# A change to a kernel

A Trainium2 kernel in raw Bass. Each change is traced through the code before it is run; then its result is given, and at the end why.

## The inputs

From the reference program:

~~~python
kernel_name = 'mk_macaron_d1_jaxref_r4_4f53df'
_drawn_inputs = setup_inputs
def setup_inputs(seed: int=0):
    np.random.seed(seed)
    _w = jnp.asarray
    def _L0_attn_setup():
        import jax, jax.numpy as jnp
        import numpy as np
        B, S, D, H, R = (8, 256, 256, 8, 32)
        DH = D // H
        def _lowrank(xh, U, V, b):
            t = jnp.einsum('bshd,hrd->bshr', xh, V)
            return jnp.einsum('bshr,hdr->bshd', t, U) + b
        key = jax.random.key(seed)
        ks = jax.random.split(key, 10)
        p = lambda k, shape: jax.random.normal(k, shape, dtype=jnp.float32) * 0.02
        return {'x': jax.random.normal(ks[0], (B, S, D), dtype=jnp.float32), 'Uq': p(ks[1], (H, DH, R)), 'Vq': p(ks[2], (H, R, DH)), 'bq': p(ks[3], (H, DH)), 'Uk': p(ks[4], (H, DH, R)), 'Vk': p(ks[5], (H, R, DH)), 'bk': p(ks[6], (H, DH)), 'Uv': p(ks[7], (H, DH, R)), 'Vv': p(ks[8], (H, R, DH)), 'bv': p(ks[9], (H, DH))}
    _L0_attn_in = _L0_attn_setup()
    def _L0_ffn_setup():
        import math
        import jax, jax.numpy as jnp
        import numpy as np
        B, T, D = (4, 1024, 256)
        H = 16
        HD = D // H
        CAP = int(1024 * 0.125)
        DFF = int(D * 4 * 2 / 3)
        EPS = 1e-06
        def rmsnorm(x, g):
            return x * jax.lax.rsqrt(jnp.mean(x * x, axis=-1, keepdims=True) + EPS) * g
        key = jax.random.key(seed)
        ks = jax.random.split(key, 9)
        s = lambda k, shape: jax.random.normal(k, shape, jnp.float32) * 0.02
        return {'x': jax.random.normal(ks[0], (B, T, D), jnp.float32), 'w_router': s(ks[1], (D,)), 'W_qkv': s(ks[2], (3 * D, D)), 'W_out': s(ks[3], (D, D)), 'g1': jnp.ones((D,), jnp.float32), 'g2': jnp.ones((D,), jnp.float32), 'W1': s(ks[4], (DFF, D)), 'W2': s(ks[5], (DFF, D)), 'W3': s(ks[6], (D, DFF))}
    _L0_ffn_in = _L0_ffn_setup()
    _d = {'L0_attn_x': _L0_attn_in['x'], 'L0_attn_Uq': _L0_attn_in['Uq'], 'L0_attn_Vq': _L0_attn_in['Vq'], 'L0_attn_bq': _L0_attn_in['bq'], 'L0_attn_Uk': _L0_attn_in['Uk'], 'L0_attn_Vk': _L0_attn_in['Vk'], 'L0_attn_bk': _L0_attn_in['bk'], 'L0_attn_Uv': _L0_attn_in['Uv'], 'L0_attn_Vv': _L0_attn_in['Vv'], 'L0_attn_bv': _L0_attn_in['bv'], 'L0_ffn_w_router': _L0_ffn_in['w_router'], 'L0_ffn_W_qkv': _L0_ffn_in['W_qkv'], 'L0_ffn_W_out': _L0_ffn_in['W_out'], 'L0_ffn_g1': _L0_ffn_in['g1'], 'L0_ffn_g2': _L0_ffn_in['g2'], 'L0_ffn_W1': _L0_ffn_in['W1'], 'L0_ffn_W2': _L0_ffn_in['W2'], 'L0_ffn_W3': _L0_ffn_in['W3']}
    _x0 = _d['L0_attn_x']
    _d['L0_attn_x'] = jax.random.normal(jax.random.fold_in(jax.random.key(seed), 1), (8, 2048, 256), dtype=_x0.dtype)
    del _x0
    return _d
def setup_inputs(seed=0):
    import zlib
    import numpy as np
    out = dict(_drawn_inputs(seed))
    spreads = {'L0_ffn_g1': (1.0, 0.6), 'L0_ffn_g2': (1.0, 0.6)}
    factors = {'L0_attn_Uq': 8.0,
     'L0_attn_Vq': 8.0,
     'L0_attn_bq': 8.0,
     'L0_attn_Uk': 8.0,
     'L0_attn_Vk': 8.0,
     'L0_attn_Uv': 8.0,
     'L0_attn_Vv': 8.0,
     'L0_attn_bv': 4.111,
     'L0_ffn_w_router': 8.0,
     'L0_ffn_W_qkv': 8.0,
     'L0_ffn_W_out': 8.0,
     'L0_ffn_W1': 8.0,
     'L0_ffn_W2': 8.0,
     'L0_ffn_W3': 8.0}
    for name, (base, spread) in spreads.items():
        noise = np.random.default_rng([zlib.crc32(name.encode()), seed]).standard_normal(out[name].shape)
        drawn = base * np.exp(spread * noise) if base else spread * noise
        out[name] = jnp.asarray(drawn.astype(out[name].dtype))
    for name, factor in factors.items():
        out[name] = (out[name] * factor).astype(out[name].dtype)
    return out
~~~

## The kernel

This version passes the check below. Parts that the changes do not touch are left out, as marked.

~~~python
from contextlib import ExitStack, contextmanager
import concourse.bass as bass
from concourse import mybir
P = 128
F32 = mybir.dt.float32
F32R = mybir.dt.float32r
U32 = mybir.dt.uint32
I32 = mybir.dt.int32
ALU = mybir.AluOpType
ACT = mybir.ActivationFunctionType
AX = mybir.AxisListType
B, S, D = 8, 2048, 256
T = S // P
H, DH = 8, 32
HG = P // DH
NG = H // HG
CAP = 128
# ... lines 18 to 21 left out
LN_EPS = 1e-5
RMS_EPS = 1e-6
LOWEST = -3.0e38
class Chain:
    def __init__(self, engine, semaphore, base=0):
        self.engine, self.semaphore, self.base, self.n = engine, semaphore, base, 0
    def step(self, instruction):
        self.n += 1
        instruction.then_inc(self.semaphore, 1)
        self.engine.wait_ge(self.semaphore, self.base + self.n)
        return instruction
# ... lines 33 to 38 left out
def score_pass(nc, tag, x, add, w_router, y, scores):
    adding = add is not None
    with ExitStack() as ctx:
        used = ctx.enter_context(cleared_semaphores(nc))
        def sb(name, shape, dt=F32):
            return ctx.enter_context(nc.sbuf_tensor(f"{tag}_{name}", shape, dt))
        def sem(name):
            handle = nc.alloc_semaphore(f"{tag}_{name}")
            used.append(handle)
            return handle
        xb = sb("x", [P, 2, T, D])
        ab = sb("add", [P, 2, T, D]) if adding else None
# ... lines 51 to 54 left out
        stats = sb("stats", [P, 2, T, 6])
        sm = sb("small", [P, 2, 12, T])
# ... lines 57 to 59 left out
        ident = sb("ident", [P, P])
        pt = ctx.enter_context(nc.psum_tensor(f"{tag}_pt", [P, P], F32))
        w_in = sem("w_in")
        x_in = [sem(f"x_in{i}") for i in range(2)]
        a_in = [sem(f"a_in{i}") for i in range(2)]
        added = sem("added")
        dve_own = sem("dve_own")
        var_ready = sem("var_ready")
        std_ready = sem("std_ready")
        affine_ready = sem("affine_ready")
        products_done = sem("products_done")
        stats_done = sem("stats_done")
# ... lines 72 to 80 left out
        def _(sp):
            sp.dma_start(w[:], w_router.partition_broadcast(P)).then_inc(w_in, 16)
            def load(i, k):
                b = 2 * i + k
                src = x[bass.ds(b * S, S), :].rearrange("(t p) d -> p t d", p=P)
                sp.dma_start(xb[:, k], src).then_inc(x_in[k], 16)
# ... lines 87 to 97 left out
        def _(pool):
# ... lines 99 to 102 left out
            if adding:
                with pool.Fori(0, B // 2) as i:
                    for k in range(2):
                        pool.wait_ge(x_in[k], i * 16 + 16)
# ... lines 107 to 112 left out
        def _(dve):
# ... lines 114 to 116 left out
            with dve.Fori(0, B // 2) as i:
                own = Chain(dve, dve_own, i * 28 + 1)
                for k in range(2):
                    if not adding:
                        dve.wait_ge(x_in[k], i * 16 + 16)
                    v = [sm[:, k, n, :] for n in range(12)]
                    for t in range(T):
                        if adding and t % 4 == 0:
                            dve.wait_ge(added, i * 8 + 4 * k + t // 4 + 1)
                        nc.vector.bn_stats(stats[:, k, t, :], xb[:, k, t, :]).then_inc(stats_done, 1)
                        if t >= 4:
                            dve.wait_ge(products_done, (i * 2 + k) * T + t - 3)
                        nc.vector.tensor_tensor_reduce(out=junk[:, t % 4, :], in0=xb[:, k, t, :], in1=w[:], scale=1.0,
                                                       scalar=0.0, op0=ALU.mult, op1=ALU.add,
                                                       accum_out=v[11][:, t:t + 1]).then_inc(products_done, 1)
                    dve.wait_ge(stats_done, (i * 2 + k + 1) * T)
                    dve.wait_ge(products_done, (i * 2 + k + 1) * T)
                    me, m2e, mo, m2o = (stats[:, k, :, n] for n in (1, 2, 4, 5))
# ... lines 135 to 139 left out
                    nc.vector.tensor_tensor(v[5], v[3], v[4], ALU.add).then_inc(var_ready, 1)
                    dve.wait_ge(std_ready, i * 2 + k + 1)
# ... lines 142 to 148 left out
                    nc.vector.tensor_scalar(v[1], v[10], -0.5, None, ALU.mult).then_inc(affine_ready, 1)
                    own.step(nc.vector.tensor_tensor(v[2], v[11], v[9], ALU.mult))
                    own.step(nc.vector.tensor_scalar(v[3], v[10], wsum[:], None, ALU.mult))
                    nc.vector.tensor_tensor(sall[:, bass.ds(i * 2 + k, 1), :].rearrange("p a t -> p (a t)"),
                                            v[2], v[3], ALU.subtract).then_inc(scores_done, 1)
        @block.scalar
        def _(act):
            with act.Fori(0, B // 2) as i:
                for k in range(2):
                    act.wait_ge(var_ready, i * 2 + k + 1)
                    nc.scalar.activation(sm[:, k, 6, :], sm[:, k, 5, :], ACT.Sqrt).then_inc(std_ready, 1)
                    act.wait_ge(affine_ready, i * 2 + k + 1)
                    act.wait_ge(y_out[k], i * 16)
                    for t in range(T):
                        last = nc.scalar.activation(yb[:, k, t, :], xb[:, k, t, :], ACT.Identity,
                                                    scale=sm[:, k, 0, t:t + 1], bias=sm[:, k, 1, t:t + 1])
# ... lines 165 to 176 left out
        def _(pe):
            pe.wait_ge(id_ready, 2)
            pe.wait_ge(scores_done, B)
            nc.tensor.transpose(pt[:], sall[:].rearrange("p b t -> p (b t)"), ident[:]).then_inc(transposed, 1)
def pick_tokens(nc, tag, scores, picked):
    with ExitStack() as ctx:
        used = ctx.enter_context(cleared_semaphores(nc))
        def sb(name, shape, dt=F32):
            return ctx.enter_context(nc.sbuf_tensor(f"{tag}_{name}", shape, dt))
        def sem(name):
            handle = nc.alloc_semaphore(f"{tag}_{name}")
            used.append(handle)
            return handle
        sc = sb("sc", [B, S])
        top = sb("top", [B, CAP])
        index = sb("index", [B, CAP], U32)
        indexf = sb("indexf", [B, CAP])
        ones = sb("ones", [B, B])
        ident = sb("ident", [B, B])
# ... lines 196 to 199 left out
        own_done = sem("own")
# ... lines 201 to 209 left out
        def _(pool):
# ... lines 211 to 213 left out
            nc.gpsimd.affine_select(out=ident[:], in_=ones[:], compare_op=ALU.is_equal, fill=0.0, base=0,
# ... lines 215 to 217 left out
        def _(dve):
            own = Chain(dve, own_done)
            dve.wait_ge(loaded, 16)
            for r in range(CAP // 8):
                eight = slice(8 * r, 8 * r + 8)
                own.step(nc.vector.max(top[:, eight], sc[:]))
                own.step(nc.vector.max_index(index[:, eight], top[:, eight], sc[:]))
                if r < CAP // 8 - 1:
                    own.step(nc.vector.match_replace(sc[:], top[:, eight], sc[:], LOWEST))
            nc.vector.tensor_copy(indexf[:], index[:]).then_inc(indices_done, 1)
            dve.wait_ge(transposed, 1)
            dve.wait_ge(consts, 4)
            nc.vector.tensor_tensor(picked, pt[:], first_row[:], ALU.add).then_inc(picked_done, 1)
            dve.wait_ge(picked_done, 1)
        @block.tensor
        def _(pe):
            pe.wait_ge(consts, 4)
            pe.wait_ge(indices_done, 1)
            nc.tensor.transpose(pt[:], indexf[:], ident[:]).then_inc(transposed, 1)
def routed_ffn(nc, tag, x, add, picked, w_qkvT, w_outT, g1, g2, w1T, w2T, w3T, y):
    adding = add is not None
    NB = 4
    ROUNDS = B // NB
    NC = D // P
# ... lines 242 to 245 left out
    with ExitStack() as ctx:
        used = ctx.enter_context(cleared_semaphores(nc))
        def sb(name, shape, dt=F32):
            return ctx.enter_context(nc.sbuf_tensor(f"{tag}_{name}", shape, dt))
        def sem(name):
            handle = nc.alloc_semaphore(f"{tag}_{name}")
            used.append(handle)
            return handle
        wqkv = sb("wqkv", [P, NC, 3 * D])
        wout = sb("wout", [P, NC, D])
        w1 = sb("w1", [P, NC, DFF])
        w2 = sb("w2", [P, NC, DFF])
        w3 = sb("w3", [P, DFF_TILES, D])
        gain = sb("gain", [P, 2, NC])
        ones = sb("ones", [P, P])
        zeros = sb("zeros", [P, P])
        ident = sb("ident", [P, P])
        causal = sb("causal", [P, P])
# ... lines 264 to 276 stand in the diff
        kspread = sb("kspread", [P, NB, NC, GH, P])
        att = sb("att", [P, NB, FH, P])
# ... lines 279 to 281 left out
        odd = sb("odd", [P, 2, NC, P])
        oT = sb("oT", [P, NC, NB, P])
        xr = sb("xr", [P, NB, D])
# ... lines 285 to 289 left out
        proc = sb("proc", [P, NB, D])
        row = sb("row", [P, NB, D])
        ps = ctx.enter_context(nc.psum_tensor(f"{tag}_ps", [P, 8, 512], F32))
# ... lines 293 to 299 stand in the diff
        std_ready = sem("std_ready")
        rstd_ready = sem("rstd_ready")
        ms_ready = sem("ms_ready")
        rms_ready = sem("rms_ready")
        scale_ready = sem("scale_ready")
        xh_done = sem("xh_done")
        hn_done = sem("hn_done")
# ... lines 307 to 309 left out
        v_done = sem("v_done")
# ... lines 311 to 327 left out
        ms2_ready = sem("ms2_ready")
        std2_ready = sem("std2_ready")
        r2_ready = sem("r2_ready")
# ... lines 331 to 336 left out
        gated_turned = sem("gated_turned")
        gatedT_done = sem("gatedT_done")
# ... lines 339 to 346 stand in the diff
        BANK_S = 0
        BANK_PT = 4
        BANK_O = 6
        BANK_W = 0
# ... lines 351 to 355 left out
        def _(sp):
            sp.dma_start(wqkv[:], w_qkvT.rearrange("(c p) n -> p c n", p=P)).then_inc(weights_in, 16)
# ... lines 358 to 368 left out
        def _(pool):
            own = Chain(pool, consts)
            own.step(nc.gpsimd.memset(ones[:], 1.0))
            own.step(nc.gpsimd.memset(zeros[:], 0.0))
            nc.gpsimd.affine_select(out=ident[:], in_=ones[:], compare_op=ALU.is_equal, fill=0.0, base=0,
# ... lines 374 to 376 left out
            nc.gpsimd.affine_select(out=head_half[:], in_=ones[:, 0:GH], compare_op=ALU.is_ge, fill=0.0, base=0,
                                    pattern=[[-FD, GH]], channel_multiplier=1).then_inc(consts, 1)
# ... lines 379 to 405 stand in the diff
                        att[:, s, DVE_HEADS:FH], att[:, s, DVE_HEADS:FH],
                        rowsum[:, s, DVE_HEADS:FH].unsqueeze(2).to_broadcast([P, FH - DVE_HEADS, P]),
# ... lines 408 to 419 stand in the diff
            own = Chain(dve, dve_own)
# ... lines 421 to 462 stand in the diff
                            dve.wait_ge(qk_done, i + 1)
                        last = nc.vector.tensor_tensor(
                            kspread[:, s, g],
# ... lines 466 to 472 stand in the diff
                        causal[:].unsqueeze(1).to_broadcast([P, FH, P]), ALU.add).then_inc(masked_done, 1)
# ... lines 474 to 480 stand in the diff
                    nc.vector.tensor_tensor(
# ... lines 482 to 487 stand in the diff
                    own.step(nc.vector.tensor_scalar(odd[:, s % 2], o[:, 1], parity[:, 1:2], None, ALU.mult))
                    nc.vector.scalar_tensor_tensor(oT[:, :, s, :], o[:, 0], parity[:, 0:1], odd[:, s % 2],
# ... lines 490 to 505 stand in the diff
                    own.step(nc.vector.scalar_tensor_tensor(
                        act1[:, s % 2].rearrange("p (n f) -> p n f", n=2), sig[:, s % 2].rearrange("p (n f) -> p n f", n=2),
                        1.0, ps[:, u:u + 2, 0:DFF_HALF], ALU.add, ALU.mult))
                    if s >= 2:
                        dve.wait_ge(gated_turned, at(s - 2))
                    nc.vector.scalar_tensor_tensor(
                        gated[:, s % 2].rearrange("p (n f) -> p n f", n=2), act1[:, s % 2].rearrange("p (n f) -> p n f", n=2),
                        0.5, ps[:, u + 2:u + 4, 0:DFF_HALF], ALU.mult, ALU.mult).then_inc(gated_done, 1)
                def final_row(s):
# ... lines 515 to 521 stand in the diff
                for s in range(NB):
# ... lines 523 to 547 stand in the diff
                                         scale=gain[:, 0, g:g + 1]).then_inc(hT_done, 1)
                act.wait_ge(qk_done, i + 1)
                for g in range(NC):
                    nc.scalar.copy(qT[:, g].rearrange("p s t -> p (s t)"), ps[:, BANK_Q + g, :]).then_inc(qT_copied, 1)
                act.wait_ge(v_done, i + 1)
                nc.scalar.copy(v[:].rearrange("p (b s) d -> p b (s d)", b=2),
                               ps[:, BANK_V:BANK_V + 2, :]).then_inc(v_copied, 1)
                for s in range(NB):
                    act.wait_ge(max_done, at(s))
                    for h in range(FH):
                        last = nc.scalar.activation(att[:, s, h], att[:, s, h], ACT.Exp, scale=ATT_SCALE,
                                                    bias=rowmax[:, s, h:h + 1], accum_out=rowsum[:, s, h:h + 1])
                    last.then_inc(exp_done, 1)
                for s in range(NB):
                    for half in range(2):
                        act.wait_ge(probs_turned, (i * NB + s) * 2 + half + 1)
                        if s >= 2 and half == 0:
                            act.wait_ge(pv_done, at(s - 2))
# ... lines 566 to 575 stand in the diff
                    nc.scalar.activation(hT[:, g].rearrange("p s t -> p (s t)"), ps[:, BANK_H2 + g, :], ACT.Copy,
                                         scale=gain[:, 1, g:g + 1]).then_inc(h2T_done, 1)
                def tanh(s):
# ... lines 579 to 582 left out
                    nc.scalar.activation(sig[:, s % 2].rearrange("p (n f) -> p n f", n=2), ps[:, u:u + 2, 0:DFF_HALF],
                                         ACT.Tanh, scale=0.5).then_inc(tanh_done, 1)
                def copy_gatedT(s):
# ... lines 586 to 589 left out
                    nc.scalar.copy(gatedT[:, s % 2, 0:4, :].rearrange("p a t -> p (a t)"), ps[:, u, :])
                    nc.scalar.copy(gatedT[:, s % 2, 4, :], ps[:, u + 1, 0:P])
                    nc.scalar.copy(gatedT[0:DFF - 5 * P, s % 2, 5, :], ps[0:DFF - 5 * P, u + 1, P:2 * P]
# ... lines 593 to 597 left out
                    if s + 2 < NB:
                        tanh(s + 2)
        @block.tensor
# ... lines 601 to 623 stand in the diff
                            last = nc.tensor.matmul(ps[:, bank + g, :], wqkv[:, c, which * D + g * P:which * D + (g + 1) * P],
# ... lines 625 to 630 stand in the diff
                    pe.wait_ge(spread_done, at(s))
                    if s >= 1:
                        pe.wait_ge(masked_done, at(s - 1))
                    for h4 in range(FH // 4):
                        g = h4 // 2
                        last = nc.tensor.matmul(ps[:, BANK_S + h4, :], qT[:, g, s, :],
# ... lines 637 to 639 left out
                for s in range(NB):
                    pe.wait_ge(dve_probs_done, at(s))
                    pe.wait_ge(pool_probs_done, at(s))
                    for half in range(2):
                        if s > 0 or half > 0:
                            pe.wait_ge(probsT_copied, (i * NB + s) * 2 + half)
                        for j in range(GH):
                            last = nc.tensor.transpose(ps[:, BANK_PT + j // 4, (j % 4) * P:(j % 4 + 1) * P],
                                                       att[:, s, half * GH + j, :], ident[:])
                        last.then_inc(probs_turned, 1)
                    for half in range(2):
# ... lines 651 to 653 left out
                        for j in (0, 2, 4, 6, 1, 3, 5, 7):
# ... lines 655 to 658 left out
                            last = nc.tensor.matmul(ps[pair * 32:pair * 32 + 32, BANK_O + s % 2, base:base + P],
                                                    v[:, s, ch:ch + 2 * FD], attT[:, s % 2, h, :], start=True, stop=True)
                    last.then_inc(pv_done, 1)
                for s in range(NB):
                    pe.wait_ge(oT_done, at(s))
                    for c in range(NC):
                        last = nc.tensor.matmul(ps[:, BANK_W + s, 0:D], oT[:, c, s, :],
                                                wout[:, c, :], start=(c == 0), stop=(c == NC - 1))
                    last.then_inc(proj_done, 1)
                for s in range(NB):
# ... lines 669 to 675 stand in the diff
                    u = bank_up(s)
                    if s >= 2:
                        pe.wait_ge(row_done, at(s - 2))
                    for w, bank in ((w1, u), (w2, u + 2)):
                        for n in range(2):
                            for c in range(NC):
                                last = nc.tensor.matmul(ps[:, bank + n, 0:DFF_HALF], hT[:, c, s, :],
                                                        w[:, c, n * DFF_HALF:(n + 1) * DFF_HALF], start=(c == 0),
                                                        stop=(c == NC - 1))
                    last.then_inc(up_done, 1)
                def down(s):
                    u = bank_up(s)
                    pe.wait_ge(gated_done, at(s))
                    for f in range(DFF_TILES):
                        m = min(P, DFF - f * P)
                        last = nc.tensor.transpose(ps[0:m, u + f // 4, (f % 4) * P:(f % 4 + 1) * P],
                                                   gated[:, s % 2, f * P:f * P + m], ident[:])
                    last.then_inc(gated_turned, 1)
                    pe.wait_ge(gatedT_done, at(s))
                    for f in range(DFF_TILES):
                        m = min(P, DFF - f * P)
                        last = nc.tensor.matmul(ps[:, u + 2, 0:D], gatedT[0:m, s % 2, f, :], w3[0:m, f, :],
# ... lines 698 to 700 left out
                up(1)
                for s in range(NB):
# ... lines 703 to 709 stand in the diff
        def sb(name, shape, dt=F32):
            return ctx.enter_context(nc.sbuf_tensor(f"{tag}_{name}", shape, dt))
        def sem(name):
            handle = nc.alloc_semaphore(f"{tag}_{name}")
            used.append(handle)
            return handle
# ... lines 716 to 720 left out
        bias = sb("bias", [P, 2, NG])
        vb = sb("vb", [P, D])
        ones = sb("ones", [P, P])
        ident = sb("ident", [P, P])
        xb = sb("x", [P, 2, T, D])
        stats = sb("stats", [P, T, 6])
        sm = sb("small", [P, 8, T])
# ... lines 728 to 739 left out
        x_in = [sem(f"x_in{k}") for k in range(2)]
        stats_done = sem("stats_done")
        dve_own = sem("dve_own")
        var_ready = sem("var_ready")
        std_ready = sem("std_ready")
        affine_ready = sem("affine_ready")
        xh_done = sem("xh_done")
# ... lines 747 to 749 left out
        v_done = sem("v_done")
# ... lines 751 to 760 left out
        def _(pool):
            nc.gpsimd.memset(ones[:], 1.0).then_inc(consts, 1)
            pool.wait_ge(consts, 1)
            nc.gpsimd.affine_select(out=ident[:], in_=ones[:], compare_op=ALU.is_equal, fill=0.0, base=0,
                                    pattern=[[-1, P]], channel_multiplier=1).then_inc(consts, 1)
        @block.sync
        def _(sp):
# ... lines 768 to 773 left out
            for n in range(2):
                sp.dma_start(bias[:, n, :], biases[n]).then_inc(factors_in, 16)
            sp.dma_start(vb[:], v_bias.partition_broadcast(P)).then_inc(factors_in, 16)
            def load(i, k):
                src = x[bass.ds((i * 2 + k) * S, S), :].rearrange("(t p) d -> p t d", p=P)
                sp.dma_start(xb[:, k], src).then_inc(x_in[k], 16)
# ... lines 780 to 803 left out
        def _(dve):
# ... lines 805 to 809 left out
            with dve.Fori(0, B // 2) as i:
                for k in range(2):
# ... lines 812 to 814 left out
                    dve.wait_ge(x_in[k], i * 16 + 16)
                    for t in range(T):
                        nc.vector.bn_stats(stats[:, t, :], xb[:, k, t, :]).then_inc(stats_done, 1)
                    dve.wait_ge(stats_done, (b + 1) * T)
                    dve.wait_ge(xh_done, b * T)
                    me, m2e, mo, m2o = (stats[:, :, n] for n in (1, 2, 4, 5))
# ... lines 821 to 825 left out
                    nc.vector.tensor_tensor(c[3], c[1], c[2], ALU.add).then_inc(var_ready, 1)
                    dve.wait_ge(std_ready, b + 1)
# ... lines 828 to 834 left out
                    for n in range(NQ):
# ... lines 836 to 843 left out
                        for m in range(2 * NG):
                            dve.wait_ge(hi_done, at * 4 + m + 1)
                            nc.vector.scalar_tensor_tensor(
                                lo[:, n % 2, m], pqk[:, m, :], bias[:, m // NG, m % NG:m % NG + 1],
                                hi[:, n % 2, m].bitcast(F32), ALU.add, ALU.subtract).then_inc(lo_done, 1)
                        dve.wait_ge(v_done, at + 1)
# ... lines 850 to 855 left out
        def _(act):
            act.wait_ge(factors_in, FACTORS)
            with act.Fori(0, B // 2) as i:
                for k in range(2):
                    b = i * 2 + k
                    act.wait_ge(var_ready, b + 1)
                    nc.scalar.activation(sm[:, 4, :], sm[:, 3, :], ACT.Sqrt).then_inc(std_ready, 1)
                    act.wait_ge(affine_ready, b + 1)
                    def normal(n):
                        for t in range(n * TQ, (n + 1) * TQ):
                            nc.scalar.activation(xb[:, k, t, :], xb[:, k, t, :], ACT.Identity,
                                                 scale=sm[:, 6, t:t + 1], bias=sm[:, 7, t:t + 1]).then_inc(xh_done, 1)
                    normal(0)
                    for n in range(NQ):
# ... lines 870 to 876 left out
                        for m in range(2 * NG):
                            act.wait_ge(qk_done, at * 4 + m + 1)
                            nc.scalar.activation(hi[:, n % 2, m], pqk[:, m, :], ACT.Identity,
                                                 bias=bias[:, m // NG, m % NG:m % NG + 1]).then_inc(hi_done, 1)
        @block.tensor
        def _(pe):
# ... lines 883 to 891 left out
            with pe.Fori(0, B // 2) as i:
                for k in range(2):
                    b = i * 2 + k
                    def turn(n):
                        for t in range(TQ):
                            if t == 0 or n == 0:
                                pe.wait_ge(xh_done, b * T + n * TQ + TQ)
# ... lines 899 to 903 left out
                    for n in range(NQ):
# ... lines 905 to 918 left out
                        last.then_inc(v_done, 1)
def attend(nc, tag, qk, v_dram, out):
    UQ = 512
    NU = S // UQ
    NC = S // P
# ... lines 924 to 935 left out
        found, first, last = {}, {}, {}
# ... lines 937 to 950 left out
    with ExitStack() as ctx:
        used = ctx.enter_context(cleared_semaphores(nc))
        def sb(name, shape, dt=F32):
            return ctx.enter_context(nc.sbuf_tensor(f"{tag}_{name}", shape, dt))
        def psum(name, shape):
            return ctx.enter_context(nc.psum_tensor(f"{tag}_{name}", shape, F32))
        def sem(name):
            handle = nc.alloc_semaphore(f"{tag}_{name}")
            used.append(handle)
            return handle
# ... lines 961 to 970 left out
        ident = sb("ident", [P, P])
# ... lines 972 to 1007 left out
        def _(sp):
# ... lines 1009 to 1034 left out
            def batch(b, last=False):
                for un in range(BU):
                    if un + 3 < BU or not last:
                        sp.wait_ge(scores, (b * BU + un) * TILES)
                        sp.sem_inc(load_turn, 1)
                        load_q(b + (un + 3) // BU, (un + 3) % BU)
                    if un == NU and not last:
                        sp.wait_ge(pv_done, (b * BU + un) * TILES)
                        sp.sem_inc(load_turn, 1)
# ... lines 1044 to 1046 left out
                if not last:
                    sp.wait_ge(pv_done, (b + 1) * BU * TILES)
                    sp.sem_inc(load_turn, 1)
# ... lines 1050 to 1082 left out
        def _(dve):
# ... lines 1084 to 1100 left out
            def batch(b, first_batch=False, last=False):
                for un in range(BU):
# ... lines 1103 to 1121 left out
                    def normalize(prev, un_close):
                        k = (un_close - 1) % BU
                        dve.wait_ge(rz_done, prev + 1)
                        dve.wait_ge(o_turned, prev + 1)
                        if un_close > 2 or not first_batch:
                            dve.wait_ge(o_out[k % 2], (b * (BU // 2) + (un_close - 1) // 2) * 16)
                        nc.vector.tensor_tensor(
                            o[:, k % 2], ps_misc[:].rearrange("p (t h d) -> p t h d", t=QT, h=HG),
                            rz[:].unsqueeze(3).to_broadcast([P, QT, HG, DH]), ALU.mult).then_inc(o_done, 1)
# ... lines 1131 to 1217 left out
        def _(pe):
# ... lines 1219 to 1227 left out
            def turn_max(unit, h):
                pe.wait_ge(neg_max_done, unit * HG + h + 1)
                nc.tensor.transpose(ps_misc[0:QT, 0:P], neg_max[:, h], ident[:]).then_inc(max_turned, 1)
# ... lines 1231 to 1243 left out
            def batch(b, first_batch=False, last=False):
                for un in range(BU):
# ... lines 1246 to 1248 left out
                    def pv(n, k, j):
# ... lines 1250 to 1253 left out
                        nc.tensor.matmul(ps_acc[h * DH:(h + 1) * DH, :], v[:, k // NU, c, h * DH:(h + 1) * DH],
                                         probs[:, j % RING], start=(c == 0), stop=(c == NC - 1)).then_inc(pv_done, 1)
# ... lines 1256 to 1332 left out
def macaron_block(nc, x, qU, qVt, qb, kU, kVt, kb, vU, vVt, vb, w_router, w_qkvT, w_outT, g1, g2, w1T, w2T, w3T,
# ... lines 1334 to 1340 left out
    with nc.sbuf_tensor("picked", [P, B], U32) as picked:
# ... lines 1342 to 1377 left out
~~~

## The check

Each version is built for the chip and then run in the instruction-level simulator with its race detector on. The run must end, and the outputs must be finite and agree with the reference within bounds. A version can fail by a data race, a semaphore race, a deadlock, NaN or inf, wrong values, a read of memory that it has not written, or a refusal by the build. The simulator fills memory that was never written with NaN and refuses most reads of bytes that still belong to an earlier tile.

## Change 1, to the kernel above

~~~diff
--- before.py
+++ after.py
@@ -264,13 +264,12 @@
         head_half = sb("head_half", [P, GH])
         head_of = sb("head_of", [P, GH])
         parity = sb("parity", [P, 2])
-        xs = sb("xs", [P, NB, D])
-        ads = sb("ads", [P, NB, D]) if adding else None
-        chosen = sb("chosen", [P, NB], U32)
-        stats = sb("stats", [P, NB, 6])
-        sm = sb("small", [P, 16, NB])
-        xh = sb("xh", [P, NB, D])
-        hn = sb("hn", [P, NB, D])
+        xs = sb("xs", [P, B, D])
+        ads = sb("ads", [P, B, D]) if adding else None
+        stats = sb("stats", [P, B, 6])
+        sm = sb("small", [P, ROUNDS, 16, NB])
+        xh = sb("xh", [P, B, D])
+        hn = sb("hn", [P, B, D])
         hT = sb("hT", [P, NC, NB, P])
         qT = sb("qT", [P, NC, NB, P])
         v = sb("v", [P, NB, D])
@@ -292,8 +291,7 @@
         ps = ctx.enter_context(nc.psum_tensor(f"{tag}_ps", [P, 8, 512], F32))
         weights_in = sem("weights_in")
         consts = sem("consts")
-        x_in = [sem(f"x_in{s}") for s in range(NB)]
-        chosen_done = sem("chosen_done")
+        x_in = [sem(f"x_in{b}") for b in range(B)]
         rows_ready = sem("rows_ready")
         dve_own = sem("dve_own")
         var_ready = sem("var_ready")
@@ -339,8 +337,7 @@
         down_done = sem("down_done")
         row_done = sem("row_done")
         row_out = sem("row_out")
-        scatter_turn = sem("scatter_turn")
-        gather_turn = sem("gather_turn")
+        stats_done = sem("stats_done")
         BANK_H = 4
         BANK_K, BANK_Q = 4, 6
         BANK_V = 0
@@ -379,27 +376,20 @@
             pool.wait_ge(consts, 5)
             nc.gpsimd.affine_select(out=head_of[:], in_=head_half[:], compare_op=ALU.is_ge, fill=0.0, base=FD - 1,
                                     pattern=[[FD, GH]], channel_multiplier=-1).then_inc(consts, 1)
-            with pool.Fori(0, ROUNDS) as i:
+            for b in range(B):
+                rows = bass.IndirectOffsetOnAxis(ap=picked[:, b:b + 1], axis=0)
+                nc.gpsimd.indirect_dma_start(out=xs[:, b, :], out_offset=None, in_=x, in_offset=rows
+                                             ).then_inc(x_in[b], 16)
+                if adding:
+                    nc.gpsimd.indirect_dma_start(out=ads[:, b, :], out_offset=None, in_=add, in_offset=rows
+                                                 ).then_inc(x_in[b], 16)
+            if adding:
+                for b in range(B):
+                    pool.wait_ge(x_in[b], 32)
+                    nc.gpsimd.tensor_tensor(xs[:, b, :], xs[:, b, :], ads[:, b, :], ALU.add).then_inc(rows_ready, 1)
+            for i in range(ROUNDS):
                 def at(s):
                     return i * NB + s + 1
-                pool.wait_ge(row_done, i * NB)
-                nc.gpsimd.tensor_copy(chosen[:], picked[:, bass.ds(i * NB, NB)]).then_inc(chosen_done, 1)
-                pool.wait_ge(chosen_done, i + 1)
-                pool.sem_inc(gather_turn, 1)
-                for s in range(NB):
-                    index = chosen[:, s:s + 1]
-                    nc.gpsimd.indirect_dma_start(
-                        out=xs[:, s, :], out_offset=None, in_=x,
-                        in_offset=bass.IndirectOffsetOnAxis(ap=index, axis=0)).then_inc(x_in[s], 16)
-                    if adding:
-                        nc.gpsimd.indirect_dma_start(
-                            out=ads[:, s, :], out_offset=None, in_=add,
-                            in_offset=bass.IndirectOffsetOnAxis(ap=index, axis=0)).then_inc(x_in[s], 16)
-                if adding:
-                    for s in range(NB):
-                        pool.wait_ge(x_in[s], i * 32 + 32)
-                        nc.gpsimd.tensor_tensor(xs[:, s, :], xs[:, s, :], ads[:, s, :],
-                                                ALU.add).then_inc(rows_ready, 1)
                 for s in range(NB):
                     pool.wait_ge(recip_done, at(s))
                     nc.gpsimd.tensor_tensor(
@@ -408,12 +398,10 @@
                         ALU.mult).then_inc(pool_probs_done, 1)
                 for s in range(NB):
                     pool.wait_ge(row_done, at(s))
-                    pool.sem_inc(scatter_turn, 1)
-                    index = chosen[:, s:s + 1]
                     nc.gpsimd.indirect_dma_start(
-                        out=y, out_offset=bass.IndirectOffsetOnAxis(ap=index, axis=0), in_=row[:, s, :],
-                        in_offset=None).then_inc(row_out, 16)
-                    pool.wait_ge(row_out, at(s) * 16)
+                        out=y, out_offset=bass.IndirectOffsetOnAxis(ap=picked[:, at(s) - 1:at(s)], axis=0),
+                        in_=row[:, s, :], in_offset=None).then_inc(row_out, 16)
+            pool.wait_ge(row_out, B * 16)
         @block.vector
         def _(dve):
             dve.wait_ge(consts, 6)
@@ -421,42 +409,43 @@
             own.step(nc.vector.tensor_reduce(parity[:], head_of[:].rearrange("p (a two) -> p two a", two=2),
                                              AX.X, ALU.add))
             dve.wait_ge(weights_in, WEIGHTS)
-            with dve.Fori(0, ROUNDS) as i:
-                own = Chain(dve, dve_own, i * ROUND_STEPS + 1)
+            def c(i, n):
+                return sm[:, i, n, :]
+            def newton(i, r, var, scratch, out, done):
+                own.step(nc.vector.tensor_tensor(c(i, scratch), c(i, r), c(i, r), ALU.mult))
+                own.step(nc.vector.tensor_tensor(c(i, scratch), c(i, scratch), c(i, var), ALU.mult))
+                own.step(nc.vector.tensor_scalar(c(i, scratch), c(i, scratch), -0.5, 1.5, ALU.mult, ALU.add))
+                nc.vector.tensor_tensor(c(i, out), c(i, r), c(i, scratch), ALU.mult).then_inc(done, 1)
+                dve.wait_ge(done, i + 1)
+            for i in range(ROUNDS):
+                now = slice(i * NB, (i + 1) * NB)
+                for s in range(NB):
+                    if adding:
+                        dve.wait_ge(rows_ready, i * NB + s + 1)
+                    else:
+                        dve.wait_ge(x_in[i * NB + s], 16)
+                    nc.vector.bn_stats(stats[:, i * NB + s, :], xs[:, i * NB + s, :]).then_inc(stats_done, 1)
+                dve.wait_ge(stats_done, (i + 1) * NB)
+                me, m2e, mo, m2o = (stats[:, now, n] for n in (1, 2, 4, 5))
+                own.step(nc.vector.tensor_tensor(c(i, 0), me, mo, ALU.add))
+                own.step(nc.vector.tensor_tensor(c(i, 1), me, mo, ALU.subtract))
+                own.step(nc.vector.tensor_tensor(c(i, 2), m2e, m2o, ALU.add))
+                own.step(nc.vector.scalar_tensor_tensor(c(i, 1), c(i, 1), 0.25, c(i, 1), ALU.mult, ALU.mult))
+                own.step(nc.vector.scalar_tensor_tensor(c(i, 2), c(i, 2), 1.0 / D, c(i, 1), ALU.mult, ALU.add))
+                nc.vector.tensor_scalar(c(i, 3), c(i, 2), LN_EPS, None, ALU.add).then_inc(var_ready, 1)
+                dve.wait_ge(std_ready, i + 1)
+                own.step(nc.vector.reciprocal(c(i, 5), c(i, 4)))
+                newton(i, 5, 3, 6, 7, rstd_ready)
+                own.step(nc.vector.tensor_tensor(c(i, 8), c(i, 2), c(i, 7), ALU.mult))
+                own.step(nc.vector.tensor_tensor(c(i, 8), c(i, 8), c(i, 7), ALU.mult))
+                own.step(nc.vector.scalar_tensor_tensor(c(i, 10), c(i, 0), -0.5, c(i, 7), ALU.mult, ALU.mult))
+                nc.vector.tensor_scalar(c(i, 8), c(i, 8), RMS_EPS, None, ALU.add).then_inc(ms_ready, 1)
+                dve.wait_ge(rms_ready, i + 1)
+                own.step(nc.vector.reciprocal(c(i, 5), c(i, 9)))
+                newton(i, 5, 8, 6, 11, scale_ready)
+            for i in range(ROUNDS):
                 def at(s):
                     return i * NB + s + 1
-                def c(n):
-                    return sm[:, n, :]
-                def newton(r, var, scratch, out, done):
-                    own.step(nc.vector.tensor_tensor(c(scratch), c(r), c(r), ALU.mult))
-                    own.step(nc.vector.tensor_tensor(c(scratch), c(scratch), c(var), ALU.mult))
-                    own.step(nc.vector.tensor_scalar(c(scratch), c(scratch), -0.5, 1.5, ALU.mult, ALU.add))
-                    nc.vector.tensor_tensor(c(out), c(r), c(scratch), ALU.mult).then_inc(done, 1)
-                    dve.wait_ge(done, i + 1)
-                for s in range(NB):
-                    if adding:
-                        dve.wait_ge(rows_ready, at(s))
-                    else:
-                        dve.wait_ge(x_in[s], i * 16 + 16)
-                    last = nc.vector.bn_stats(stats[:, s, :], xs[:, s, :])
-                    own.step(last)
-                me, m2e, mo, m2o = (stats[:, :, n] for n in (1, 2, 4, 5))
-                own.step(nc.vector.tensor_tensor(c(0), me, mo, ALU.add))
-                own.step(nc.vector.tensor_tensor(c(1), me, mo, ALU.subtract))
-                own.step(nc.vector.tensor_tensor(c(2), m2e, m2o, ALU.add))
-                own.step(nc.vector.scalar_tensor_tensor(c(1), c(1), 0.25, c(1), ALU.mult, ALU.mult))
-                own.step(nc.vector.scalar_tensor_tensor(c(2), c(2), 1.0 / D, c(1), ALU.mult, ALU.add))
-                nc.vector.tensor_scalar(c(3), c(2), LN_EPS, None, ALU.add).then_inc(var_ready, 1)
-                dve.wait_ge(std_ready, i + 1)
-                own.step(nc.vector.reciprocal(c(5), c(4)))
-                newton(5, 3, 6, 7, rstd_ready)
-                own.step(nc.vector.tensor_tensor(c(8), c(2), c(7), ALU.mult))
-                own.step(nc.vector.tensor_tensor(c(8), c(8), c(7), ALU.mult))
-                own.step(nc.vector.scalar_tensor_tensor(c(10), c(0), -0.5, c(7), ALU.mult, ALU.mult))
-                nc.vector.tensor_scalar(c(8), c(8), RMS_EPS, None, ALU.add).then_inc(ms_ready, 1)
-                dve.wait_ge(rms_ready, i + 1)
-                own.step(nc.vector.reciprocal(c(5), c(9)))
-                newton(5, 8, 6, 11, scale_ready)
                 for s in range(NB):
                     for g in range(NC):
                         if s == 0 and g == 0:
@@ -466,7 +455,7 @@
                             ps[:, BANK_K + g, s * P:(s + 1) * P].unsqueeze(1).to_broadcast([P, GH, P]),
                             head_of[:].unsqueeze(2).to_broadcast([P, GH, P]), ALU.mult)
                     last.then_inc(spread_done, 1)
-                for s in range(NB):
+                def mask(s):
                     dve.wait_ge(scores_done, at(s))
                     nc.vector.tensor_tensor(
                         att[:, s], ps[:, BANK_S:BANK_S + 4, :].rearrange("p b (h k) -> p (b h) k", k=P),
@@ -474,7 +463,7 @@
                     dve.wait_ge(masked_done, at(s))
                     own.step(nc.vector.tensor_reduce(rowmax[:, s], att[:, s], AX.X, ALU.max, negate=True))
                     nc.vector.tensor_scalar(rowmax[:, s], rowmax[:, s], ATT_SCALE, None, ALU.mult).then_inc(max_done, 1)
-                for s in range(NB):
+                def normalize(s):
                     dve.wait_ge(exp_done, at(s))
                     nc.vector.reciprocal(rowsum[:, s], rowsum[:, s]).then_inc(recip_done, 1)
                     dve.wait_ge(recip_done, at(s))
@@ -482,6 +471,12 @@
                         att[:, s, 0:DVE_HEADS], att[:, s, 0:DVE_HEADS],
                         rowsum[:, s, 0:DVE_HEADS].unsqueeze(2).to_broadcast([P, DVE_HEADS, P]),
                         ALU.mult).then_inc(dve_probs_done, 1)
+                mask(0)
+                mask(1)
+                for s in range(NB):
+                    normalize(s)
+                    if s + 2 < NB:
+                        mask(s + 2)
                 for s in range(NB):
                     o = ps[:, BANK_O + s % 2, :].rearrange("p (g two t) -> p two g t", g=NC, two=2)
                     dve.wait_ge(pv_done, at(s))
@@ -490,16 +485,16 @@
                                                    ALU.mult, ALU.add).then_inc(oT_done, 1)
                 for s in range(NB):
                     dve.wait_ge(proj_done, at(s))
-                    nc.vector.tensor_tensor(xr[:, s, :], ps[:, BANK_W + s, 0:D], xh[:, s, :],
+                    nc.vector.tensor_tensor(xr[:, s, :], ps[:, BANK_W + s, 0:D], xh[:, at(s) - 1, :],
                                             ALU.add).then_inc(xr_done, 1)
                     dve.wait_ge(xr_done, at(s))
                     own.step(nc.vector.tensor_tensor_reduce(out=sq[:, s, :], in0=xr[:, s, :], in1=xr[:, s, :],
                                                             scale=1.0, scalar=0.0, op0=ALU.mult, op1=ALU.add,
-                                                            accum_out=sm[:, 12, s:s + 1]))
-                nc.vector.tensor_scalar(c(13), c(12), 1.0 / D, RMS_EPS, ALU.mult, ALU.add).then_inc(ms2_ready, 1)
+                                                            accum_out=sm[:, i, 12, s:s + 1]))
+                nc.vector.tensor_scalar(c(i, 13), c(i, 12), 1.0 / D, RMS_EPS, ALU.mult, ALU.add).then_inc(ms2_ready, 1)
                 dve.wait_ge(std2_ready, i + 1)
-                own.step(nc.vector.reciprocal(c(5), c(14)))
-                newton(5, 13, 6, 15, r2_ready)
+                own.step(nc.vector.reciprocal(c(i, 5), c(i, 14)))
+                newton(i, 5, 13, 6, 15, r2_ready)
                 def gate(s):
                     u = bank_up(s)
                     dve.wait_ge(tanh_done, at(s))
@@ -515,7 +510,9 @@
                     u = bank_up(s)
                     dve.wait_ge(down_done, at(s))
                     own.step(nc.vector.tensor_tensor(proc[:, s, :], ps[:, u + 2, 0:D], xr[:, s, :], ALU.add))
-                    nc.vector.scalar_tensor_tensor(row[:, s, :], proc[:, s, :], 0.5, xs[:, s, :],
+                    if i > 0:
+                        dve.wait_ge(row_out, i * NB * 16)
+                    nc.vector.scalar_tensor_tensor(row[:, s, :], proc[:, s, :], 0.5, xs[:, at(s) - 1, :],
                                                    ALU.mult, ALU.add).then_inc(row_done, 1)
                 gate(0)
                 gate(1)
@@ -523,25 +520,25 @@
                     final_row(s)
                     if s + 2 < NB:
                         gate(s + 2)
-                assert own.n == ROUND_STEPS, own.n
         @block.scalar
         def _(act):
             act.wait_ge(weights_in, WEIGHTS)
-            with act.Fori(0, ROUNDS) as i:
+            for i in range(ROUNDS):
+                act.wait_ge(var_ready, i + 1)
+                nc.scalar.activation(sm[:, i, 4, :], sm[:, i, 3, :], ACT.Sqrt).then_inc(std_ready, 1)
+                act.wait_ge(ms_ready, i + 1)
+                nc.scalar.activation(sm[:, i, 9, :], sm[:, i, 8, :], ACT.Sqrt).then_inc(rms_ready, 1)
+                act.wait_ge(scale_ready, i + 1)
+                for s in range(NB):
+                    nc.scalar.activation(xh[:, i * NB + s, :], xs[:, i * NB + s, :], ACT.Identity, scale=sm[:, i, 7, s:s + 1],
+                                         bias=sm[:, i, 10, s:s + 1]).then_inc(xh_done, 1)
+                for s in range(NB):
+                    act.wait_ge(xh_done, i * NB + s + 1)
+                    nc.scalar.activation(hn[:, i * NB + s, :], xh[:, i * NB + s, :], ACT.Copy, scale=sm[:, i, 11, s:s + 1]
+                                         ).then_inc(hn_done, 1)
+            for i in range(ROUNDS):
                 def at(s):
                     return i * NB + s + 1
-                act.wait_ge(var_ready, i + 1)
-                nc.scalar.activation(sm[:, 4, :], sm[:, 3, :], ACT.Sqrt).then_inc(std_ready, 1)
-                act.wait_ge(ms_ready, i + 1)
-                nc.scalar.activation(sm[:, 9, :], sm[:, 8, :], ACT.Sqrt).then_inc(rms_ready, 1)
-                act.wait_ge(scale_ready, i + 1)
-                for s in range(NB):
-                    nc.scalar.activation(xh[:, s, :], xs[:, s, :], ACT.Identity, scale=sm[:, 7, s:s + 1],
-                                         bias=sm[:, 10, s:s + 1]).then_inc(xh_done, 1)
-                for s in range(NB):
-                    act.wait_ge(xh_done, at(s))
-                    nc.scalar.activation(hn[:, s, :], xh[:, s, :], ACT.Copy, scale=sm[:, 11, s:s + 1]
-                                         ).then_inc(hn_done, 1)
                 act.wait_ge(h_turned, i + 1)
                 for g in range(NC):
                     nc.scalar.activation(hT[:, g].rearrange("p s t -> p (s t)"), ps[:, BANK_H + g, :], ACT.Copy,
@@ -566,10 +563,10 @@
                         nc.scalar.copy(attT[:, s % 2, half * GH:(half + 1) * GH].rearrange("p (b h) t -> p b (h t)", b=2),
                                        ps[:, BANK_PT:BANK_PT + 2, :]).then_inc(probsT_copied, 1)
                 act.wait_ge(ms2_ready, i + 1)
-                nc.scalar.activation(sm[:, 14, :], sm[:, 13, :], ACT.Sqrt).then_inc(std2_ready, 1)
+                nc.scalar.activation(sm[:, i, 14, :], sm[:, i, 13, :], ACT.Sqrt).then_inc(std2_ready, 1)
                 act.wait_ge(r2_ready, i + 1)
                 for s in range(NB):
-                    nc.scalar.activation(hn[:, s, :], xr[:, s, :], ACT.Copy, scale=sm[:, 15, s:s + 1]
+                    nc.scalar.activation(hn[:, at(s) - 1, :], xr[:, s, :], ACT.Copy, scale=sm[:, i, 15, s:s + 1]
                                          ).then_inc(h2_done, 1)
                 act.wait_ge(h2_turned, i + 1)
                 for g in range(NC):
@@ -601,23 +598,18 @@
         def _(pe):
             pe.wait_ge(weights_in, WEIGHTS)
             pe.wait_ge(consts, 6)
-            with pe.Fori(0, ROUNDS) as i:
+            for i in range(ROUNDS):
                 def at(s):
                     return i * NB + s + 1
                 for s in range(NB):
                     pe.wait_ge(hn_done, at(s))
-                    if s == 0:
-                        pe.wait_ge(row_done, i * NB)
+                    if s == 0 and i > 0:
+                        pe.wait_ge(row_done, i * NB - 1)
                     for g in range(NC):
                         last = nc.tensor.transpose(ps[:, BANK_H + g, s * P:(s + 1) * P],
-                                                   hn[:, s, g * P:(g + 1) * P], ident[:])
+                                                   hn[:, at(s) - 1, g * P:(g + 1) * P], ident[:])
                 last.then_inc(h_turned, 1)
                 pe.wait_ge(hT_done, i * NC + NC)
-                for s in range(NB):
-                    for c in range(NC):
-                        last = nc.tensor.matmul(ps[:, BANK_V + s // 2, (s % 2) * D:(s % 2 + 1) * D], hT[:, c, s, :],
-                                                wqkv[:, c, 2 * D:3 * D], start=(c == 0), stop=(c == NC - 1))
-                last.then_inc(v_done, 1)
                 for which, bank in ((1, BANK_K), (0, BANK_Q)):
                     for g in range(NC):
                         for c in range(NC):
@@ -625,6 +617,13 @@
                                                     hT[:, c].rearrange("p s t -> p (s t)"), start=(c == 0),
                                                     stop=(c == NC - 1))
                 last.then_inc(qk_done, 1)
+                if i > 0:
+                    pe.wait_ge(row_done, i * NB)
+                for s in range(NB):
+                    for c in range(NC):
+                        last = nc.tensor.matmul(ps[:, BANK_V + s // 2, (s % 2) * D:(s % 2 + 1) * D], hT[:, c, s, :],
+                                                wqkv[:, c, 2 * D:3 * D], start=(c == 0), stop=(c == NC - 1))
+                last.then_inc(v_done, 1)
                 pe.wait_ge(qT_copied, i * NC + NC)
                 pe.wait_ge(v_copied, i + 1)
                 for s in range(NB):
@@ -669,7 +668,7 @@
                     pe.wait_ge(h2_done, at(s))
                     for g in range(NC):
                         last = nc.tensor.transpose(ps[:, BANK_H2 + g, s * P:(s + 1) * P],
-                                                   hn[:, s, g * P:(g + 1) * P], ident[:])
+                                                   hn[:, at(s) - 1, g * P:(g + 1) * P], ident[:])
                 last.then_inc(h2_turned, 1)
                 pe.wait_ge(h2T_done, i * NC + NC)
                 def up(s):
@@ -703,7 +702,6 @@
                     down(s)
                     if s + 2 < NB:
                         up(s + 2)
-ROUND_STEPS = 44
 def project(nc, tag, x, lowrank, biases, v_bias, qk, v_dram):
     with ExitStack() as ctx:
         used = ctx.enter_context(cleared_semaphores(nc))
~~~

### Trace

1. The hunks, in order.
- `xs`, `ads`, `xh`, `hn` go from [P,4,256] to [P,8,256]. `stats` goes to 8 slots, `sm` to [P,2,16,4], and `chosen` disappears.
- `x_in` goes from 4 to 8 semaphores. `chosen_done`, `scatter_turn` and `gather_turn` go, and `stats_done` arrives.
- Pool: all gathers and adds come first, indices come straight from `picked`, the loop is unrolled, and the wait after each scatter becomes one final wait.
- DVE: statistics of both rounds come first under one `own`. `mask` and `normalize` are interleaved. `xh`, `xs` and `sm` are re-indexed, and `final_row` gains a `row_out` wait.
- ACT: both rounds' normalisation comes first. `hn` and `sm` are re-indexed.
- PE: the first transposes wait for `row_done` 3 in round 1. V moves after K/Q, behind `row_done` 4. `ROUND_STEPS` is deleted.

2. Space. DFF = 682, so per partition: weights 6144+2048+5456+5456+6144 = 25248; four P×P constants 2048; xs, ads, xh, hn 32768; kspread and att 65536. hT, qT, v, xr, proc, row and oT are 28672, and odd is 2048. The unprinted attT, sq, sig, act1, gated and gatedT, with shapes inferred from use, are about 16384+4096+16368+6144 = 42992. Small tiles stay under 2 KiB. The sum is about 199.3 KB plus those small tiles, near 201000 bytes against about 212992 usable (the Trainium skill's SBUF page gives ≈208 KiB). The margin is about 11 KiB. Semaphores grow by 4-3+1 = 2.

3. Gathers. For b=0..7, `ap=picked[:, b:b + 1]` is a [P,1] column of U32. `picked` is written in `pick_tokens`, which ends with `dve.wait_ge(picked_done, 1)`, and nothing printed writes it again, so the late scatters see the same indices. Each `x_in[b]` gets 32 with the add, or 16 without. Pool waits 32, which is both DMAs in full; DVE waits 16 in the other case. `rows_ready` reaches b+1 in b order, and DVE waits `i * NB + s + 1`: 1 for the first slot, 5 for round 1's first, 8 for the last.

4. DVE statistics. Are `bn_stats` results complete before use? `stats_done` gets one per slot and the wait is 4, then 8. `stats[:, now, n]` is [P,4], matching `c(i, 0)`. `own` starts at base 0 with the parity step, n=1, and simply continues. The old chain restarted at `i * ROUND_STEPS + 1`; the new count has no reset and no other incrementer, so each wait equals the number of increments made. Dropping four `bn_stats` steps per round leaves 40 a round, 81 in all. `newton(i, ...)` waits `done` at i+1 for each of rstd, scale and r2, each incremented once a round.

5. ACT prologue. It waits `var_ready`, `ms_ready` and `scale_ready` at 1, then at 2. DVE waits on `std_ready` and `rms_ready`, which ACT gives in the same order. Round 1 on DVE does not depend on anything ACT does later than its square roots, and ACT's xh/hn work of round 0 needs only `xh_done` from itself. No cycle. Columns 7, 10 and 11 are complete before `scale_ready`, as `own.step` and `newton` wait each. The tail uses 5, 6 and 12 to 15 of the same `i`, which leaves them intact.

6. hn across rounds. Round 0's second norm writes `hn[:, at(s) - 1]`, slots 0..3. Their earlier readers are the first transposes, and ACT has waited `h_turned`. Round 1's values in slots 4..7 are untouched until round 1's own tail. `xh[:, at(s) - 1]` and `xs[:, at(s) - 1]` name the right batch in both rounds (0 and 4 for s=0) and are never overwritten.

7. Mask order: mask 0, mask 1, norm 0, mask 2, norm 1, mask 3, norm 2, norm 3. Could this lock? norm 0 needs exp 0, which needs `max_done` 1 and, before it on ACT, the v copy. V is issued before the scores, and `v_copied` gates the scores. Scores 2 needs `masked_done` 2, already given; scores 3 needs mask 2, which needs only norm 0 ahead of it. Pool takes `recip_done` in order 1..4. PE's probability transposes follow all scores. Nothing waits backwards, and every slice of att, rowmax and rowsum is separate by s. In round 1 the same holds with values 5..8.

8. PE in round 1. `pe.wait_ge(row_done, i * NB - 1)` is 3: rows 0, 1 and 2 are read out. The only outstanding PSUM reader of round 0 is then `final_row(3)` on bank `bank_up(3) + 2`, since tanh, gate and the gatedT copy of s=3 precede `down(3)`'s last matmuls. H and K write banks 4,5 and Q writes 6,7. Does that bank equal 6? The body of `bank_up` is left out. If `bank_up(3)` is 0, the reader is at bank 2 and H, K and Q are clear. If it is 4, Q would meet it. No printed line fixes which; the placement of V (banks 0,1) and the scores (0..3) behind `row_done` 4 fits the first. The suspicion stays open on an unseen line.

9. V after K/Q. It reads hT, which ACT rewrites only after `h2_turned`. It writes banks 0,1 while DVE reads 4,5 and ACT reads 6,7, all different banks. Two complete groups share each bank one after the other, so the second start clears only bits, not data. ACT waits `qk_done`, copies Q, then waits `v_done`, matching PE's order.

10. Without `Fori`, what crosses rounds? hT in round 1 is written after `h_turned` 2, which follows `up(3)`'s matmuls; the Trainium skill's TensorE page says MATMULs complete in program order. qT, v, kspread, att, attT and oT have PE as their last reader and are rewritten only after a round 1 PE increment. xr's round 0 reader on ACT is covered by `h2_done`, which PE waited. rowsum's Pool reader is covered by `pool_probs_done`.

11. Scatters. In round 1, `dve.wait_ge(row_out, i * NB * 16)` is 64. Can another increment fill it? Round 1's first scatter needs `row_done` 5, which follows that wait, so at the first wait only four DMAs can have incremented and 64 means all four in full. This heeds the warning of the Trainium skill's DMA page on shared semaphores. For s=1..3 the value is already past. The end wait is 128 = 8×16. Pool never waits for round 0's scatters to complete before the round 1 probabilities, and its `row_done` waits of round 0 need nothing that it issues later, so no cycle forms.

12. Several scatters to `y` may now be in flight. Each column of `picked` holds one batch's rows through `first_row`, and max/`match_replace` yields distinct positions, so the rows are disjoint. All have plain writes, with no accumulation. How a checker bounds an indirect destination is not shown.

13. Weighing: no certain fault was found. The riskiest new access is Q in banks 6,7 behind `row_done` 3, which only the unseen `bank_up` can settle. Next come the overlapping scatters, closed for the addresses by the batch-wise columns of `picked`, and the reuse of `row`, closed by the 64 wait. The forecast is a pass, with a data race as the residual.

Verdict before the run: it passes the check (chance of passing: 77 in 100).

### Result

The version passed the check.

## Why change 1 passed

A near version failed with a semaphore race:

~~~text
SemaphoreRace: DVE (I-765) waits for semaphore $102 f1_x_in0 >= 16, which can be met by Pool (I-687) (incremented it to 16) and also by Pool (I-699) (incremented it to 32): on hardware the wait may pass after either.
~~~

From that version to this one:

~~~diff
--- before.py
+++ after.py
@@ -292,5 +292,5 @@
         weights_in = sem("weights_in")
         consts = sem("consts")
-        x_in = [sem(f"x_in{s}") for s in range(NB)]
+        x_in = [sem(f"x_in{b}") for b in range(B)]
         rows_ready = sem("rows_ready")
         dve_own = sem("dve_own")
@@ -380,11 +380,11 @@
                 rows = bass.IndirectOffsetOnAxis(ap=picked[:, b:b + 1], axis=0)
                 nc.gpsimd.indirect_dma_start(out=xs[:, b, :], out_offset=None, in_=x, in_offset=rows
-                                             ).then_inc(x_in[b % NB], 16)
+                                             ).then_inc(x_in[b], 16)
                 if adding:
                     nc.gpsimd.indirect_dma_start(out=ads[:, b, :], out_offset=None, in_=add, in_offset=rows
-                                                 ).then_inc(x_in[b % NB], 16)
+                                                 ).then_inc(x_in[b], 16)
             if adding:
                 for b in range(B):
-                    pool.wait_ge(x_in[b % NB], 32 * (b // NB + 1))
+                    pool.wait_ge(x_in[b], 32)
                     nc.gpsimd.tensor_tensor(xs[:, b, :], xs[:, b, :], ads[:, b, :], ALU.add).then_inc(rows_ready, 1)
             for i in range(ROUNDS):
@@ -424,5 +424,5 @@
                         dve.wait_ge(rows_ready, i * NB + s + 1)
                     else:
-                        dve.wait_ge(x_in[s], i * 16 + 16)
+                        dve.wait_ge(x_in[i * NB + s], 16)
                     nc.vector.bn_stats(stats[:, i * NB + s, :], xs[:, i * NB + s, :]).then_inc(stats_done, 1)
                 dve.wait_ge(stats_done, (i + 1) * NB)
~~~

The riskiest place is the gather semaphores. The kernel above also reused `x_in[s]` in both rounds, but `pool.wait_ge(row_done, i * NB)` held round 1's gathers until DVE had finished round 0. The change removes that wait and issues all eight batches' gathers at once.

The near version still used `x_in[b % NB]`, so batches 0 and 4 both incremented `f1_x_in0`, and batch 4's increment was ordered neither after DVE's wait nor after batch 0's increment. The message names it: the wait for 16 can be met by I-687, which took it to 16, or by I-699, which took it to 32. These are likely the gathers of b = 0 and b = 4, in the pass without an add.

The deciding rule, from the message, is that a wait must not be open to an increment that it does not count and that is ordered neither after the wait nor after the increments that it counts. The Trainium skill's DMA page gives the chip's reason: engines finish independently, so a later DMA's partial increments can fill the count before the earlier data has landed.

Here `x_in = [sem(f"x_in{b}") for b in range(B)]` gives each batch its own semaphore, and `dve.wait_ge(x_in[i * NB + s], 16)` has one producer. With an add, two DMAs share it, but `pool.wait_ge(x_in[b], 32)` needs both in full. `row_out` is shared too, yet the wait for 64 precedes `row_done` 5, so only four scatters can have incremented it.

The trace in hindsight. The forecast was right. Step 3 decided it: one `x_in[b]` per batch, waited at its full 16 or 32. It did not name the removed `row_done` wait that had protected the old shared semaphores. Step 11 closed the same hazard for `row_out`. The counts hold: 40 chain steps a round, 81 in all, two more semaphores.

Step 8 rested on the left-out `bank_up`; the pass, in the simulator only, speaks against an unordered meeting with Q's banks 6 and 7. Step 2's shapes for left-out tiles were inferred, and the build accepted the space. Step 12's doubt about how the checker treats overlapping scatters is settled for this run.

To carry over. When indirect loads of several rounds are hoisted out of a loop, list the waits removed with the loop and check that each DMA semaphore's wait value can be met only by the full set of DMAs it stands for; otherwise the later load must be ordered after the wait or after the increments that it counts, or have its own semaphore, or the wait must need all the DMAs that share the semaphore in full.
